# A change to a kernel

A Trainium2 kernel in raw Bass. Each change is traced through the code before it is run; then its result is given, and at the end why.

## The inputs

From the reference program:

~~~python
kernel_name = 'mk_adaln_ffn_d2_seqx_r4_25aa64'
~~~

The reference program's inputs, by name, type and shape:

~~~text
x: float32 [32, 64, 1024]
itok_B_0_15: int32 [32]
L0_cond_weight: float32 [16, 1024, 1024]
L0_ffn_W_base: float32 [1024, 1024]
L0_ffn_b_base: float32 [1024]
L0_ffn_W_router: float32 [8, 1024]
L0_ffn_lora_A: float32 [8, 16, 1024]
L0_ffn_lora_B: float32 [8, 1024, 16]
L1_cond_weights: float32 [16, 64, 64]
L1_ffn_up: float32 [16, 64, 256]
L1_ffn_down: float32 [16, 256, 64]
L1_ffn_perm: int32 [1024]
~~~

## The kernel

This version passes the check below. Parts that the changes do not touch are left out, as marked.

~~~python
from contextlib import ExitStack
import concourse.bass as bass
from concourse import mybir
F32 = mybir.dt.float32
F32R = mybir.dt.float32r
I32 = mybir.dt.int32
ALU = mybir.AluOpType
ACT = mybir.ActivationFunctionType
AX_X = mybir.AxisListType.X
P = 128
SEQS, TOK, D = 32, 64, 1024
IDS = 16
EXPERTS, RANK = 8, 16
HEADS, HD, HIDDEN = 16, 64, 256
ER = EXPERTS * RANK
AR = ER + EXPERTS
KT = D // P
SQ = 32
PAIRS = SEQS // 2
GSEQ = 8
GP = GSEQ // 2
GROUPS = SEQS // GSEQ
GT = GSEQ * TOK
STEPS = KT
LAST = GROUPS * STEPS
XBUF = 4
HALF = D // 2
BIG = -3.0e38
SEQ_BITS = 5
CS = KT // 2
SPLIT_ORDER = (0, 1, 4, 2, 3, 5, 6, 7)
C_SLOT = 13
GATHERS = range(PAIRS // 4, PAIRS // 4 + KT)
def build(nc, xT, x_seq, ids, adapters, w_base, b_base, lora_a_router, lora_b, mix, up, down, perm, out):
    ctx = ExitStack()
    with ctx:
        def sem(name):
            return ctx.enter_context(nc.semaphore(name))
        start = (nc.sbuf_base + P - 1) // P * P
        used = [0]
        def region(kib):
            used[0] += int(kib * 1024)
            return start + used[0] - int(kib * 1024)
        def at(offset, name, shape, dt=F32):
            return nc.alloc_sbuf_tensor_at(name, shape, dt, offset=offset)
        weights_at = region(64)
        ring = at(weights_at, "ring", [P, KT, 2, D])
        base_t = at(weights_at, "base_t", [P, KT, 2, KT, P], F32R)
        c_at = region(64)
        c_all = at(c_at, "c_all", [P, KT, SEQS * TOK])
        c_lo = at(c_at, "c_lo", [P, KT, SEQS * TOK], F32R)
        split_at = region(32)
        base_rows = at(split_at, "base_rows", [P, KT, KT, P])
        c_hi = at(split_at, "c_hi", [P, KT, GT], F32R)
        b_hi = at(split_at + 4 * 4096, "b_hi", [P, KT, P], F32R)
# ... lines 56 to 62 left out
        x_in_at = region(8)
        x_in = at(x_in_at, "x_in", [P, 2, 2, KT, TOK])
        up_raw = at(x_in_at, "up_raw", [P, HIDDEN])
        up_hi = at(x_in_at + 2048, "up_hi", [P, HIDDEN], F32R)
# ... lines 67 to 107 left out
        perm_sb = at(region(0.03125), "perm_sb", [P, KT], I32)
        row_in = at(region(0.03125), "row_in", [P, KT], I32)
        row_out = at(region(0.03125), "row_out", [P, KT], I32)
        ids_sb = at(region(0.125), "ids_sb", [1, SEQS], I32)
        order = at(region(0.625), "order", [1, 5, SEQS], I32)
        ahead = at(region(0.03125), "ahead", [P, EXPERTS])
        score, first, second, rest, mixw = small[:5]
        m1, m2, gap, th, best1, best2, w1, w2 = (
            (small[5] if i < 4 else small[6])[:, 2 * (i % 4):2 * (i % 4) + 1] for i in range(8))
        assert used[0] <= nc.sbuf_usable_end - start
        wide = [ctx.enter_context(nc.psum_tensor(f"wide{i}", [P, 2, GT], F32)) for i in range(2)]
        bank4 = ctx.enter_context(nc.psum_tensor("bank4", [P, GT], F32))
        y_wide = ctx.enter_context(nc.psum_tensor("y_wide", [P, 2, GT], F32))
        bank7 = ctx.enter_context(nc.psum_tensor("bank7", [P, GT], F32))
        banks = [wide[i // 2][:, i % 2, :] for i in range(4)] + \
            [bank4[:, :], y_wide[:, 0, :], y_wide[:, 1, :], bank7[:, :]]
        acc = [banks[0:2], banks[2:4]]
        turn_ps, router_ps, hw_ps = banks[4:6], banks[6], banks[7]
        base_ps = [banks[4:6], banks[2:4]]
        b_ps = banks[0:2]
        sorted_ps = banks[7]
        u_ps, c_ps, d_ps = banks[0:4], banks[4], banks[7]
        y_ps = y_wide[:, :, 0:GT // 2].rearrange("f z (p t) -> f p z t", t=TOK)
        second_ps, tr_ps, last_hw_ps, last_d_ps = banks[7], banks[5], banks[5], banks[4]
        half_ps = banks[3]
        ids_in, sort_ids_in, perm_in, ar_in, b_in, bias_in, mix_in, up_in = (
            sem(n) for n in ("ids_in", "sort_ids_in", "perm_in", "ar_in", "b_in", "bias_in", "mix_in", "up_in"))
        base_in = [sem(f"base_in{j}") for j in range(KT)]
        x_in_in = [sem(f"x_in_in{i}") for i in range(2)]
        slot_in = [[sem(f"slot_in{z}_{k}") for k in range(KT)] for z in range(2)]
        xres_in = [sem(f"xres_in{i}") for i in range(XBUF)]
        stored = sem("stored")
        down_in = [sem(f"down_in{i}") for i in range(2)]
        waited = sem("waited")
        mix_ready, mix_begun, down_begun, half_kept = (
            sem(n) for n in ("mix_ready", "mix_begun", "down_begun", "half_kept"))
        ident_ok, consts, number_ok, sorting, placed_ok, sorted_done, order_ok = (
            sem(n) for n in ("ident_ok", "consts", "number_ok", "sorting", "placed_ok", "sorted_done", "order_ok"))
        loads_ok = sem("loads_ok")
        rows_ok, row_in_step, row_out_step = (sem(n) for n in ("rows_ok", "row_in_step", "row_out_step"))
        b_tr, b_hi_ok, b_ok, base_tr, base_turned, base_hi_ok, base_ok = (
            sem(n) for n in ("b_tr", "b_hi_ok", "b_ok", "base_tr", "base_turned", "base_hi_ok", "base_ok"))
        block_done, c_tok_ok, turn_done, c_pair_ok, c_kept, last_kept = (
            sem(n) for n in ("block_done", "c_tok_ok", "turn_done", "c_pair_ok", "c_kept", "last_kept"))
        router_done, gap_ok, tanh_ok, chain, hw_ok, hw_tr_done, hw_t_ok = (
            sem(n) for n in ("router_done", "gap_ok", "tanh_ok", "chain", "hw_ok", "hw_tr_done", "hw_t_ok"))
# ... lines 154 to 160 left out
        bias_rows = b_base.rearrange("(d a) -> d a", a=1)
        def over_steps(eng, step, first=2):
            for j in range(first):
                step(0, j)
            with eng.Fori(0, GROUPS - 1) as g:
                for j in range(first, STEPS + first):
                    step(g + j // STEPS, j % STEPS)
            for j in range(first, STEPS):
                step(GROUPS - 1, j)
        def last_seqs(eng):
            return [eng.value_load(order[0:1, 2, (z + 1) * PAIRS - 1:(z + 1) * PAIRS], min_val=0, max_val=SEQS - 1)
                    for z in range(2)]
        def c_bank(g, j):
            return second_ps if early(g, j, 2) and j == 1 else c_ps
        def early(g, j, n):
            return isinstance(g, int) and g * STEPS + j < n
        def halved(g, j):
            return not late(g, j, XBUF)
        def late(g, j, n):
            return isinstance(g, int) and g * STEPS + j >= LAST - n
        def act_of(g, j):
            return act_last if late(g, j, 3) and j % 2 == 1 else act_sb
        def d_bank(g, j):
            return last_d_ps if late(g, j, 1) else d_ps
        def y_split(g, j):
            return (y_hi_last, y_lo_last) if late(g, j, 1) else (y_hi, y_lo)
        def c_hi_of(g, part):
            if part == 0:
                return c_hi_slots[:, bass.ds((g % 2) * (C_SLOT * GT), 2 * GT)].rearrange("p (k t) -> p k t", t=GT)
            return c_hi[:, part * KT // CS:(part + 1) * KT // CS, :]
        def c_hi_row(g, k):
            if k < KT // CS:
                return c_hi_slots[:, bass.ds((g % 2) * (C_SLOT * GT) + k * GT, GT)]
            return c_hi[:, k, :]
        def hw_slot(g):
            return bass.ds((g % 2) * GT, GT)
        block = ctx.enter_context(nc.Block(no_gpsimd_drain=True))
        @block.sync
        def _(sp):
            sp.dma_start(perm_sb[:, :], perm).then_inc(perm_in, 16)
            sp.dma_start(my_id[:, :], ids.rearrange("(s a) -> s a", a=1)).then_inc(sort_ids_in, 16)
            sp.dma_start(ids_sb[:, :], ids.rearrange("(a s) -> a s", a=1)).then_inc(ids_in, 16)
            sp.wait_ge(order_ok, 1)
            def of_order(row, t, z, most):
                return sp.value_load(order[0:1, row, bass.ds(t + z * PAIRS, 1)], min_val=0, max_val=most)
            def first_x():
                for z in range(2):
                    sp.dma_start(x_in[:, 0, z, :, :], x_seq[bass.ds(of_order(2, 0, z, SEQS - 1), 1), :, :, :]
                                 .rearrange("a p k t -> p (a k) t")).then_inc(x_in_in[0], 16)
            def load_pair(t):
                if isinstance(t, int) and t == 0:
                    first = of_order(1, 0, 0, IDS - 1)
                    for k in range(KT):
                        sp.dma_start(ring[:, k, 0, :], adapters[bass.ds(first, 1), k * P:(k + 1) * P, :]
                                     .rearrange("a p o -> p (a o)")).then_inc(slot_in[0][k], 16)
                    return
                which = [of_order(1, t, z, IDS - 1) for z in range(2)]
                changed = [of_order(3, t, z, 1) for z in range(2)]
                def rows(z, k):
                    sp.dma_start(ring[:, k, z, :], adapters[bass.ds(which[z], 1), k * P:(k + 1) * P, :]
                                 .rearrange("a p o -> p (a o)")).then_inc(slot_in[z][k], 16)
                def rows_of(lists):
                    for k in range(KT):
                        sp.wait_ge(block_done, (t - 1) * KT + k + 1)
                        for z in lists:
                            rows(z, k)
                if isinstance(t, int) and t == 1:
                    with sp.If(changed[0]):
                        for k in range(KT):
                            rows(1, k)
                            sp.wait_ge(block_done, k + 1)
                            rows(0, k)
                    with sp.Else():
                        for k in range(KT):
                            rows(1, k)
                    return
                with sp.If(changed[0]):
                    with sp.If(changed[1]):
                        rows_of((0, 1))
                    with sp.Else():
                        rows_of((0,))
                with sp.Else():
                    with sp.If(changed[1]):
                        rows_of((1,))
            first_x()
            load_pair(0)
            load_pair(1)
            with sp.Fori(1, PAIRS // 2) as i:
                load_pair(i * 2)
                load_pair(i * 2 + 1)
            def load_up(j):
                for head in range(2):
                    sp.dma_start(up_raw[head * HD:(head + 1) * HD, :],
                                 up[:, (2 * j + head) * HIDDEN:(2 * j + head + 1) * HIDDEN]).then_inc(up_in, 16)
            def load_down(j):
                sp.dma_start(down_sb[:, j % 2, :, :, :], down[:, 2 * j:2 * j + 2, :, :]).then_inc(down_in[j % 2], 16)
            def load_mix(g, p):
                which = [sp.value_load(ids_sb[0:1, bass.ds(g * GSEQ + 2 * p + z, 1)], min_val=0, max_val=IDS - 1)
                         for z in range(2)]
                for z in range(2):
                    sp.dma_start(mix_sb[z * TOK:(z + 1) * TOK, bass.ds(g % 2, 1), p, :],
                                 mix[bass.ds(which[z], 1), :, :].rearrange("a c d -> c a d")).then_inc(mix_in, 16)
            sp.wait_ge(ids_in, 16)
            for p in range(GP):
                load_mix(0, p)
            sp.wait_ge(block_done, PAIRS * KT)
            load_up(0)
            load_down(0)
            load_down(1)
            def step(g, j):
                g1, j1 = g + (j + 1) // STEPS, (j + 1) % STEPS
                sp.wait_ge(up_ok, g * STEPS + j + 1)
                load_up(j1)
                if 2 <= j < 2 + GP and not (isinstance(g, int) and g == GROUPS - 1):
                    if j == 2:
                        sp.wait_ge(mix_ready, g + 1)
                    load_mix(g + 1, j - 2)
                sp.wait_ge(d_done, g * STEPS + j)
                load_down(j1)
            sp.wait_ge(up_ok, 1)
            load_up(1)
            with sp.Fori(0, GROUPS - 1) as g:
                for j in range(1, STEPS + 1):
                    step(g + j // STEPS, j % STEPS)
# ... lines 285 to 287 left out
        def _(pool):
            def on_its_own():
                pool.sem_inc(waited, 1)
            def gather(dst, table, rows, signal):
                pool.indirect_dma_start(dst, None, table, bass.IndirectOffsetOnAxis(ap=rows, axis=0)) \
                    .then_inc(signal, 16)
            def next_row(rows, stepped, j, n):
                pool.tensor_scalar(rows[:, j:j + 1], rows[:, j:j + 1], 1, None, ALU.add).then_inc(stepped, 1)
                pool.wait_ge(stepped, n + 1)
                on_its_own()
            pool.iota(spots[:, 0:2 * SEQS], pattern=[[0, 2], [1, SEQS]], base=0, channel_multiplier=0,
                      allow_small_or_imprecise_dtypes=True).then_inc(number_ok, 1)
            pool.iota(spots[:, 2 * SEQS:4 * SEQS], pattern=[[0, 2], [-1, SEQS]], base=SEQS - 1, channel_multiplier=0,
                      allow_small_or_imprecise_dtypes=True).then_inc(number_ok, 1)
            pool.iota(sooner[:, :], pattern=[[-1, SEQS]], base=SEQS, channel_multiplier=0,
                      allow_small_or_imprecise_dtypes=True).then_inc(number_ok, 1)
            pool.iota(my_number[:, :], pattern=[[0, 1]], base=0, channel_multiplier=1,
                      allow_small_or_imprecise_dtypes=True).then_inc(number_ok, 1)
            pool.memset(ones[:, :], 1.0).then_inc(number_ok, 1)
            pool.memset(ident[:, :], 0.0).then_inc(ident_ok, 1)
            pool.wait_ge(ident_ok, 1)
            pool.affine_select(out=ident[:, :], in_=ident[:, :], compare_op=ALU.not_equal, fill=1.0, base=0,
                               pattern=[[-1, P]], channel_multiplier=1).then_inc(ident_ok, 1)
            pool.iota(ahead[:, :], pattern=[[-1, EXPERTS]], base=EXPERTS, channel_multiplier=0,
                      allow_small_or_imprecise_dtypes=True).then_inc(consts, 1)
            pool.sem_inc(c_kept, 2)
            pool.wait_ge(perm_in, 16)
            for j in range(KT):
                gather(base_rows[:, j, :, :].rearrange("p k o -> p (k o)"), w_base, perm_sb[:, j:j + 1], base_in[j])
            def keep_pair(t):
                seqs = [pool.value_load(order[0:1, 2, bass.ds(t + z * PAIRS, 1)], min_val=0, max_val=SEQS - 1)
                        for z in range(2)]
                pool.wait_ge(c_pair_ok, t * 2 + 2)
                on_its_own()
                for z in range(2):
                    pool.tensor_copy(c_all[:, :, bass.ds(seqs[z] * TOK, TOK)], c_pair[:, :, z * TOK:(z + 1) * TOK]) \
                        .then_inc(c_kept, 1)
            pool.wait_ge(order_ok, 1)
            for t in range(PAIRS - 1):
                keep_pair(t)
                if t in GATHERS:
                    j = t - GATHERS[0]
                    gather(b_rows[:, j, :], lora_b, perm_sb[:, j:j + 1], b_in)
                    gather(bias[:, j:j + 1], bias_rows, perm_sb[:, j:j + 1], bias_in)
            pool.wait_ge(rows_ok, 2)
            for s in range(XBUF):
                next_row(row_in, row_in_step, s, s)
                gather(xres[:, s, :], x_rows, row_in[:, s:s + 1], xres_in[s])
            def store(g, j, src):
                pool.indirect_dma_start(out_rows, bass.IndirectOffsetOnAxis(ap=row_out[:, j:j + 1], axis=0),
                                        src, None).then_inc(stored, 16)
            def finish(g, j):
                b, nj = j % XBUF, (j + XBUF) % STEPS
                next_row(row_out, row_out_step, j, g * STEPS + j)
                refills = not late(g, j, XBUF)
                if refills:
                    next_row(row_in, row_in_step, nj, g * STEPS + j + XBUF)
                pool.wait_ge(fin_ok, g * STEPS + j + 1)
                on_its_own()
                if refills:
                    gather(xres[:, b, :], x_rows, row_in[:, nj:nj + 1], xres_in[b])
                store(g, j, out_sb[:, :] if refills else xres[:, b, :])
            with pool.Fori(0, GROUPS - 1) as g:
                for j in range(STEPS):
                    finish(g, j)
            for j in range(STEPS):
                finish(GROUPS - 1, j)
            pool.wait_ge(stored, LAST * 16)
        @block.tensor
        def _(pe):
            def transposes(dst, srcs, signal):
                for i, src in enumerate(srcs):
                    last = pe.transpose(dst[i // 4][:, (i % 4) * P:(i % 4 + 1) * P], src, ident[:, :])
                last.then_inc(signal, 1)
            def landings(t):
                return [pe.value_load(order[0:1, 4, bass.ds(t + z * PAIRS, 1)], min_val=16, max_val=16 * PAIRS)
                        for z in range(2)]
            def adapter_blocks(i, half, ks, landed):
                for k in ks:
                    if k == 0:
                        pe.wait_ge(x_in_in[half], i * 32 + 32)
                    for z in range(2):
                        pe.wait_ge(slot_in[z][k], landed[z])
                    for h in range(2):
                        for z in range(2):
                            last = pe.matmul(acc[half][h][z * TOK:(z + 1) * TOK, :], x_in[:, half, z, k, :],
                                             ring[:, k, z, h * HALF:(h + 1) * HALF],
                                             start=(k == 0), stop=(k == KT - 1), skip_group_check=True)
                    last.then_inc(block_done, 1)
            def twin_blocks(ks):
                for k in ks:
                    if k == 0:
                        pe.wait_ge(x_in_in[0], 32)
                    pe.wait_ge(slot_in[0][k], 16)
                    for h in range(2):
                        for z in range(2):
                            last = pe.matmul(acc[0][h][z * TOK:(z + 1) * TOK, :], x_in[:, 0, z, k, :],
                                             ring[:, k, 0, h * HALF:(h + 1) * HALF],
                                             start=(k == 0), stop=(k == KT - 1), skip_group_check=True)
                    last.then_inc(block_done, 1)
            def turn(t):
                pe.wait_ge(c_tok_ok, 2)
                transposes(turn_ps, [c_tok[:, k * P:(k + 1) * P] for k in range(KT)], turn_done)
            def router(t):
                pe.wait_ge(c_pair_ok, t * 2 + 2)
                for k in range(KT):
                    for z in range(2):
                        toks = slice(z * TOK, (z + 1) * TOK)
                        last = pe.matmul(router_ps[toks, 0:AR], c_pair[:, k, toks], ar_sb[:, k, :],
                                         start=(k == 0), stop=(k == KT - 1), skip_group_check=True)
                last.then_inc(router_done, 1)
            def turn_hw(t):
                pe.wait_ge(hw_ok, t + 1)
                for z in range(2):
                    half = slice(z * ER // 2, (z + 1) * ER // 2)
                    last = pe.matmul(hw_ps[half, 0:P], hw[:, half], ident[:, :], start=True, stop=True,
                                     skip_group_check=True)
                last.then_inc(hw_tr_done, 1)
            def turn_base(j):
                pe.wait_ge(base_in[j], 16)
                if j >= 2:
                    pe.wait_ge(base_turned, j - 1)
                transposes(base_ps[j % 2], [base_rows[:, j, k, :] for k in range(KT)], base_tr)
            def pair(i, half):
                t = i * 2 + half
                landed = landings(t)
                adapter_blocks(i, half, range(0, 5), landed)
                turn_hw(t - 2)
                router(t - 1)
                adapter_blocks(i, half, range(5, 8), landed)
            pe.wait_ge(placed_ok, 1)
            pe.matmul(sorted_ps[:, 0:4 * SEQS], ones[:, :], placed[:, :], start=True, stop=True).then_inc(sorted_done, 1)
            pe.wait_ge(ident_ok, 2)
            for j in range(5):
                turn_base(j)
            for j in range(5, KT):
                twin_blocks([j - 5])
                turn_base(j)
            twin_blocks(range(KT - 5, KT))
            pe.wait_ge(loads_ok, 1)
            pe.wait_ge(base_turned, KT)
            pe.wait_ge(ar_in, 16)
            landed = landings(1)
            adapter_blocks(0, 1, range(0, 5), landed)
            router(0)
            adapter_blocks(0, 1, range(5, 8), landed)
            with pe.Fori(1, PAIRS // 2 - 1) as i:
                pair(i, 0)
                pair(i, 1)
            pair(PAIRS // 2 - 1, 0)
            landed = landings(PAIRS - 1)
            adapter_blocks(PAIRS // 2 - 1, 1, range(0, 5), landed)
            turn_hw(PAIRS - 3)
            router(PAIRS - 2)
            pe.wait_ge(b_in, KT * 16)
            transposes(b_ps, [b_rows[:, j, :] for j in range(KT)], b_tr)
            adapter_blocks(PAIRS // 2 - 1, 1, range(5, 8), landed)
            turn_hw(PAIRS - 2)
            turn(PAIRS - 1)
            router(PAIRS - 1)
            def base_leads(g, j, part):
                if part == 0 and not early(g, j, 3):
                    pe.wait_ge(x1_ok, g * STEPS + j)
                if j == 0:
                    pe.wait_ge(c_hi_ok, g * CS + part + 1)
                for k in range(part * KT // CS, (part + 1) * KT // CS):
                    for w in range(2):
                        pe.matmul(c_bank(g, j)[:, :], base_t[:, j, w, k, :],
                                  c_hi_row(g, k), start=(k == 0 and w == 0), stop=False)
            def base_lows(g, j, part):
                if j == 0:
                    pe.wait_ge(c_lo_ok, g * CS + part + 1)
                for k in range(part * KT // CS, (part + 1) * KT // CS):
                    last = pe.matmul(c_bank(g, j)[:, :], base_t[:, j, 0, k, :], c_lo[:, k, bass.ds(g * GT, GT)],
                                     start=False, stop=False)
                if j == STEPS - 1:
                    last.then_inc(part_used, 1)
            def base(g, j, part):
                base_leads(g, j, part)
                base_lows(g, j, part)
            def lora(g, j):
                if j == 0:
                    pe.wait_ge(hw_hi_ok, g + 1)
                pe.matmul(c_bank(g, j)[:, :], b_hi[:, j, :], hw_hi[:, hw_slot(g)], start=False, stop=False)
                pe.matmul(c_bank(g, j)[:, :], b_lo[:, j, :], hw_hi[:, hw_slot(g)], start=False, stop=False)
                if j == 0:
                    pe.wait_ge(hw_lo_ok, g + 1)
                pe.matmul(c_bank(g, j)[:, :], b_hi[:, j, :], hw_lo[:, bass.ds(g * GT, GT)],
                          start=False, stop=True).then_inc(c_done, 1)
            def to_tokens(j, ps):
                transposes([ps], [xres[:, j % XBUF, p * P:(p + 1) * P] for p in range(GP)], tr_done)
# ... lines 479 to 491 left out
            def up_heads(g, j):
# ... lines 493 to 495 left out
                for m in range(2):
                    if m == 1 and not early(g, j, 1) and not late(g, j, 3):
                        pe.wait_ge(half_kept, g * STEPS + j)
                    for n, (w, y) in enumerate(((up_hi, y_hi), (up_lo, y_hi), (up_hi, y_lo))):
# ... lines 500 to 522 left out
            def down_heads(g, j):
                pe.wait_ge(down_in[j % 2], (g * (STEPS // 2) + j // 2 + 1) * 16)
                if not late(g, j, 1):
                    pe.wait_ge(fin_ok, g * STEPS + j)
                for m in range(2):
                    pe.wait_ge(act_ok, (g * STEPS + j) * 4 + 2 * m + 2)
                    for head in range(2):
                        last = pe.matmul(d_bank(g, j)[head * HD:(head + 1) * HD, :], down_sb[:, j % 2, head, m, :],
                                         act_of(g, j)[:, 2 * m + head, :], start=(m == 0), stop=(m == 1),
                                         skip_group_check=True)
                last.then_inc(d_done, 1)
            def first_step():
                pe.wait_ge(base_ok, 1)
                for part in range(CS):
                    base_leads(0, 0, part)
                pe.wait_ge(base_ok, 2)
                pe.wait_ge(hw_t_ok, (PAIRS - 1) * 2)
                base_leads(0, 1, 0)
# ... lines 541 to 550 left out
            def second_step():
                lora(0, 1)
                pe.wait_ge(x1_ok, 1)
                to_tokens(0, tr_ps)
                base(0, 2, 0)
                mix_tokens(0, 0)
                base(0, 2, 1)
            def third_step():
                base(0, 2, 2)
                base(0, 2, 3)
                lora(0, 2)
                pe.wait_ge(y_ok, 1)
                mix_tokens(0, 1)
                up_heads(0, 0)
# ... lines 565 to 578 left out
            def step(g, j):
                if early(g, j, 1):
                    first_step()
                    return
                if early(g, j, 2):
                    second_step()
                    return
                if early(g, j, 3):
                    third_step()
                    return
                if early(g, j, 6) and j == 5:
                    pe.wait_ge(base_ok, KT)
                g1, j1 = (g, j - 1) if j >= 1 else (g - 1, STEPS - 1)
                g2, j2 = (g, j - 2) if j >= 2 else (g - 1, STEPS + j - 2)
                g3, j3 = (g, j - 3) if j >= 3 else (g - 1, STEPS + j - 3)
                for part in range(CS):
                    base(g, j, part)
# ... lines 596 to 599 left out
                down_halves(g3, j3)
                if not early(g1, j1, 1):
                    pe.wait_ge(y_ok, g * STEPS + j - 1)
                mix_tokens(g1, j1)
# ... lines 604 to 606 left out
        def _(act):
            act.dma_start(all_ids[:, :], ids.rearrange("(a s) -> a s", a=1).broadcast_to([SEQS, SEQS])) \
                .then_inc(sort_ids_in, 16)
            act.dma_start(ar_sb[:, :, :], lora_a_router.rearrange("(k p) e -> p k e", p=P)).then_inc(ar_in, 16)
            def out_of_acc(t, half):
                act.wait_ge(block_done, (t + 1) * KT)
                nc.scalar.copy(c_tok[:, 0:HALF], acc[half][0][:, :]).then_inc(c_tok_ok, 1)
            def turned(t):
                act.wait_ge(turn_done, 1)
                act.wait_ge(c_kept, t * 2 + 2)
                nc.scalar.copy(c_pair[:, 0:KT // 2, :], turn_ps[0][:, :].rearrange("p (k t) -> p k t", t=P)) \
                    .then_inc(c_pair_ok, 1)
            def keep_last(half, seqs):
                for z in range(2):
                    nc.scalar.copy(c_all[:, half * KT // 2:(half + 1) * KT // 2, bass.ds(seqs[z] * TOK, TOK)],
                                   turn_ps[half][:, :].rearrange("p (k z t) -> p k z t", z=2, t=TOK)[:, :, z, :]) \
                        .then_inc(last_kept, 1)
            def tanh(t):
                act.wait_ge(gap_ok, t + 1)
                nc.scalar.activation(th, gap, ACT.Tanh, scale=0.5).then_inc(tanh_ok, 1)
            def base_leading(j):
                act.wait_ge(block_done, (PAIRS - 1) * KT + j + 1)
                nc.scalar.copy(base_t[:, j, 0, :, :], base_rows[:, j, :, :]).then_inc(base_hi_ok, 1)
            def load_x(t, half):
                for z in range(2):
                    seq = act.value_load(order[0:1, 2, bass.ds(t + z * PAIRS, 1)], min_val=0, max_val=SEQS - 1)
                    act.dma_start(x_in[:, half, z, :, :],
                                  x_seq[bass.ds(seq, 1), :, :, :].rearrange("a p k t -> p (a k) t")) \
                        .then_inc(x_in_in[half], 16)
            def next_x(t, half):
                act.wait_ge(block_done, (t + 1) * KT)
                load_x(t + 2, half)
            for j in range(KT):
                if j == 5:
                    act.wait_ge(order_ok, 1)
                    load_x(1, 1)
                act.wait_ge(base_tr, j + 1)
                for h in range(2):
                    last = nc.scalar.copy(base_rows[:, j, h * KT // 2:(h + 1) * KT // 2, :],
                                          base_ps[j % 2][h][:, :].rearrange("p (k o) -> p k o", o=P))
                last.then_inc(base_turned, 1)
            for t in range(2):
                next_x(t, t)
                tanh(t)
            with act.Fori(1, PAIRS // 2 - 1) as i:
                for half in range(2):
                    next_x(i * 2 + half, half)
                    tanh(i * 2 + half)
            for j in range(0, 5):
                base_leading(j)
            tanh(PAIRS - 2)
            act.wait_ge(b_tr, 1)
            act.wait_ge(base_ok, 3)
            for h in range(2):
                last = nc.scalar.copy(b_hi[:, h * KT // 2:(h + 1) * KT // 2, :],
                                      b_ps[h][:, :].rearrange("p (j o) -> p j o", o=P))
            last.then_inc(b_hi_ok, 1)
            for j in range(5, 7):
                base_leading(j)
            seqs = last_seqs(act)
            out_of_acc(PAIRS - 1, 1)
            turned(PAIRS - 1)
            keep_last(0, seqs)
            def c_leading(g, part):
                ks = slice(part * KT // CS, (part + 1) * KT // CS)
                if part > 0 and not (isinstance(g, int) and g == 0):
                    act.wait_ge(part_used, (g - 1) * CS + part + 1)
                nc.scalar.copy(c_hi_of(g, part), c_all[:, ks, bass.ds(g * GT, GT)]).then_inc(c_hi_ok, 1)
            def hw_leading(g):
                nc.scalar.copy(hw_hi[:, hw_slot(g)], hw_t[:, bass.ds(g * GT, GT)]).then_inc(hw_hi_ok, 1)
            def gelu(g, j, i):
                act.wait_ge(u_done, (g * STEPS + j) * 2 + i // 2 + 1)
                nc.scalar.activation(act_of(g, j)[:, i, :], u_ps[i][:, :], ACT.Gelu).then_inc(act_ok, 1)
            def x1_tokens(way, x1_tok, ps):
                act.wait_ge(tr_done, way + 1)
                nc.scalar.copy(x1_tok[:, :], ps[:, :]).then_inc(x1_tok_ok, 1)
            def up_leading(g, j):
                act.wait_ge(up_in, (g * STEPS + j) * 32 + 32)
                nc.scalar.copy(up_hi[:, :], up_raw[:, :]).then_inc(up_hi_ok, 1)
            def y_leading(g, j):
                act.wait_ge(y_done, g * STEPS + j + 1)
                nc.scalar.copy(y_split(g, j)[0][:, :].rearrange("f (p z t) -> f p z t", z=2, t=TOK), y_ps)                     .then_inc(y_hi_ok, 1)
            def mix_here(g):
                act.wait_ge(mix_in, (g + 1) * (GSEQ * 16))
                nc.scalar.copy(mix_now[:, :, :], mix_sb[:, bass.ds(g % 2, 1), :, :].rearrange("c a p d -> c (a p) d")) \
                    .then_inc(mix_ready, 1)
            def step(g, j):
                g1, j1 = (g, j - 1) if j >= 1 else (g - 1, STEPS - 1)
                if early(g, j, 1):
                    act.wait_ge(base_ok, 5)
                    act.wait_ge(c_kept, PAIRS * 2)
                    act.wait_ge(last_kept, 4)
                    for part in range(CS):
                        c_leading(g, part)
                    tanh(PAIRS - 1)
                    base_leading(7)
                    up_leading(g, j)
                    act.wait_ge(base_ok, 6)
                    act.wait_ge(hw_t_ok, PAIRS * 2)
                    hw_leading(g)
                    mix_here(g)
                    return
                if early(g, j, 2):
                    x1_tokens(0, x1_tok, tr_ps)
                    y_leading(g1, j1)
                    return
                g2, j2 = (g, j - 2) if j >= 2 else (g - 1, STEPS + j - 2)
                splits = j == STEPS - 1 and not late(g, j, 1)
                if splits:
                    for part in range(1, CS):
                        c_leading(g + 1, part)
                gelu(g2, j2, 0)
                gelu(g2, j2, 1)
                if late(g, j, 1):
                    y_leading(g1, j1)
                    x1_tokens(1, x1_last, last_d_ps)
                gelu(g2, j2, 2)
                if not late(g, j, 1):
                    y_leading(g1, j1)
                if j == 0:
                    mix_here(g)
                gelu(g2, j2, 3)
                up_leading(g1, j1)
                if j == 5 and not late(g, j, STEPS):
                    hw_leading(g + 1)
                    if early(g, j, STEPS):
                        act.wait_ge(base_ok, KT)
                    c_leading(g + 1, 0)
            over_steps(act, step)
            y_leading(GROUPS - 1, STEPS - 1)
            for i in range(4):
                gelu(GROUPS - 1, STEPS - 2, i)
            up_leading(GROUPS - 1, STEPS - 1)
            for i in range(4):
                gelu(GROUPS - 1, STEPS - 1, i)
        @block.vector
        def _(dve):
            LINKS = 13
            n_sort = [0]
            def sorted_by(ins):
                n_sort[0] += 1
                ins.then_inc(sorting, 1)
                dve.wait_ge(sorting, n_sort[0])
            shift = float(1 << SEQ_BITS)
            dve.wait_ge(sort_ids_in, 32)
# ... lines 752 to 760 left out
            dve.wait_ge(sorted_done, 1)
            sorted_by(nc.vector.tensor_copy(lists[:, :], sorted_ps[0:1, 0:4 * SEQS]))
            sorted_by(nc.vector.tensor_scalar(order[:, 1, :], lists[:, 0:SEQS], SEQ_BITS, None, ALU.logical_shift_right))
            nc.vector.memset(equal[:, 0:1], 0.0)
# ... lines 765 to 772 left out
            back = dve.value_load(cut[0:1, 0:1], min_val=1, max_val=SEQS - 1)
            nc.vector.tensor_copy(order[:, 0, 0:PAIRS], lists[:, bass.ds(back + 2 * SEQS, PAIRS)])
            sorted_by(nc.vector.tensor_copy(order[:, 0, PAIRS:SEQS], lists[:, bass.ds(SEQS - back, PAIRS)]))
            nc.vector.tensor_scalar(order[:, 2, :], order[:, 0, :], SEQS - 1, None, ALU.bitwise_and)
            sorted_by(nc.vector.tensor_scalar(order[:, 1, :], order[:, 0, :], SEQ_BITS, None, ALU.logical_shift_right))
# ... lines 778 to 780 left out
            nc.vector.memset(order[:, 3, PAIRS:PAIRS + 1], 0)
            nc.vector.memset(order[:, 3, PAIRS + 1:PAIRS + 2], 1).then_inc(order_ok, 1)
            dve.wait_ge(order_ok, 1)
            sorted_by(nc.vector.tensor_copy(counts[:, 0, :, :], order[:, 3, :].rearrange("a (z t) -> a z t", z=2)))
            for n in range(4):
# ... lines 786 to 796 left out
            def out_of_acc(t, half):
                dve.wait_ge(block_done, (t + 1) * KT)
                nc.vector.tensor_copy(c_tok[:, HALF:D], acc[half][1][:, :]).then_inc(c_tok_ok, 1)
            def turn_pair(t, half):
                dve.wait_ge(block_done, (t + 1) * KT)
                dve.wait_ge(c_kept, t * 2 + 2)
                for q in range(P // SQ):
                    for r in range(P // SQ):
                        last = nc.vector.transpose(
                            c_pair[r * SQ:(r + 1) * SQ, :, q * SQ:(q + 1) * SQ],
                            wide[half][q * SQ:(q + 1) * SQ, :, :]
                            .rearrange("p h (k r f) -> p (h k) r f", k=KT // 2, f=SQ)[:, :, r, :])
                last.then_inc(c_pair_ok, 2)
            def turned(t):
                dve.wait_ge(turn_done, 1)
                dve.wait_ge(c_kept, t * 2 + 2)
                nc.vector.tensor_copy(c_pair[:, KT // 2:KT, :],
                                      turn_ps[1][:, :].rearrange("p (k t) -> p k t", t=P)) \
                    .then_inc(c_pair_ok, 1)
            def route(t):
                n = [0]
                def link(ins):
                    n[0] += 1
                    ins.then_inc(chain, 1)
                    dve.wait_ge(chain, t * LINKS + n[0])
# ... lines 822 to 848 left out
            def hw_turned(t, hw_ps=hw_ps):
                seqs = [dve.value_load(order[0:1, 2, bass.ds(t + z * PAIRS, 1)], min_val=0, max_val=SEQS - 1)
                        for z in range(2)]
                dve.wait_ge(hw_tr_done, t + 1)
                for z in range(2):
                    nc.vector.tensor_copy(hw_t[:, bass.ds(seqs[z] * TOK, TOK)], hw_ps[:, z * TOK:(z + 1) * TOK]) \
                        .then_inc(hw_t_ok, 1)
            def keep_last(half, seqs):
                for z in range(2):
                    nc.vector.tensor_copy(c_all[:, half * KT // 2:(half + 1) * KT // 2, bass.ds(seqs[z] * TOK, TOK)],
                                          turn_ps[half][:, :].rearrange("p (k z t) -> p k z t", z=2, t=TOK)[:, :, z, :]) \
                        .then_inc(last_kept, 1)
            def base_rest(j):
                dve.wait_ge(base_hi_ok, j + 1)
                nc.vector.tensor_tensor(base_t[:, j, 1, :, :], base_rows[:, j, :, :],
                                        base_t[:, j, 0, :, :].bitcast(F32), ALU.subtract).then_inc(base_ok, 1)
            def pair(t, half):
                turn_pair(t, half)
                hw_turned(t - 1)
                route(t)
# ... lines 869 to 893 left out
            def c_rest(g, part):
                ks = slice(part * KT // CS, (part + 1) * KT // CS)
                dve.wait_ge(c_hi_ok, g * CS + part + 1)
                nc.vector.tensor_tensor(c_lo[:, ks, bass.ds(g * GT, GT)], c_all[:, ks, bass.ds(g * GT, GT)],
                                        c_hi_of(g, part).bitcast(F32), ALU.subtract).then_inc(c_lo_ok, 1)
            def hw_rest(g):
                dve.wait_ge(hw_hi_ok, g + 1)
                nc.vector.tensor_tensor(hw_lo[:, bass.ds(g * GT, GT)], hw_t[:, bass.ds(g * GT, GT)],
                                        hw_hi[:, hw_slot(g)].bitcast(F32), ALU.subtract).then_inc(hw_lo_ok, 1)
            def layer0_out(g, j):
                b = j % XBUF
                dve.wait_ge(c_done, g * STEPS + j + 1)
                dve.wait_ge(xres_in[b], (g * (STEPS // XBUF) + j // XBUF + 1) * 16)
                nc.vector.scalar_tensor_tensor(out=xres[:, b, :], in0=c_bank(g, j)[:, :], scalar=bias[:, j:j + 1],
                                               in1=xres[:, b, :], op0=ALU.add, op1=ALU.add).then_inc(x1_ok, 1)
            def up_rest(g, j):
                dve.wait_ge(up_hi_ok, g * STEPS + j + 1)
                nc.vector.tensor_tensor(up_lo[:, :], up_raw[:, :], up_hi[:, :].bitcast(F32),
                                        ALU.subtract).then_inc(up_ok, 1)
            def y_rest(g, j):
                dve.wait_ge(y_hi_ok, g * STEPS + j + 1)
                y_hi, y_lo = y_split(g, j)
                nc.vector.tensor_tensor(y_lo[:, :].rearrange("f (p z t) -> f p z t", z=2, t=TOK), y_ps,
                                        y_hi[:, :].bitcast(F32).rearrange("f (p z t) -> f p z t", z=2, t=TOK),
                                        ALU.subtract).then_inc(y_ok, 1)
            def result(g, j):
                b, n = j % XBUF, g * STEPS + j
                to = xres[:, b, :] if late(g, j, XBUF) else out_sb[:, :]
                dve.wait_ge(d_done, n + 1)
                if early(g, j, 1):
                    dve.wait_ge(base_ok, 7)
                elif not late(g, j, XBUF):
                    dve.wait_ge(stored, n * 16)
                if halved(g, j):
                    nc.vector.tensor_tensor(xres[:, b, :], half_ps[:, :], xres[:, b, :], ALU.add).then_inc(half_kept, 1)
                    dve.wait_ge(half_kept, n + 1)
                nc.vector.tensor_tensor(to, d_bank(g, j)[:, :], xres[:, b, :], ALU.add).then_inc(fin_ok, 1)
            def x1_turned(g, j):
                b = j % XBUF
                dve.wait_ge(x1_ok, g * STEPS + j + 1)
                dve.wait_ge(y_done, g * STEPS + j)
                for q in range(P // SQ):
                    for f in range(P // SQ):
                        last = nc.vector.transpose(
                            x1_tok[q * SQ:(q + 1) * SQ, :].rearrange("p (c f) -> p c f", f=P)[:, :, f * SQ:(f + 1) * SQ],
                            xres[f * SQ:(f + 1) * SQ, b, :].rearrange("p (c q t) -> p c q t", c=GP, t=SQ)[:, :, q, :])
                last.then_inc(x1_tok_ok, 1)
# ... lines 941 to 991 left out
def kernel(x, itok_B_0_15, L0_cond_weight, L0_ffn_W_base, L0_ffn_b_base, L0_ffn_W_router, L0_ffn_lora_A,
# ... lines 993 to 1014 left out
    args = [nc.dram_tensor(f"{k}_dram", a.shape, mybir.dt.from_np(a.dtype), kind="ExternalInput").ap()
            for k, a in arrays.items()]
    out = nc.dram_tensor("out_dram", (D, SEQS * TOK), F32, kind="ExternalOutput").ap()
# ... lines 1018 to 1021 left out
~~~

## The check

Each version is built for the chip and then run in the instruction-level simulator with its race detector on. The run must end, and the outputs must be finite and agree with the reference within bounds. A version can fail by a data race, a semaphore race, a deadlock, NaN or inf, wrong values, a read of memory that it has not written, or a refusal by the build. The simulator fills memory that was never written with NaN and refuses most reads of bytes that still belong to an earlier tile.

## Change 1, to the kernel above

~~~diff
--- before.py
+++ after.py
@@ -30,6 +30,7 @@
 CS = KT // 2
 SPLIT_ORDER = (0, 1, 4, 2, 3, 5, 6, 7)
 C_SLOT = 13
+SOON = 5
 GATHERS = range(PAIRS // 4, PAIRS // 4 + KT)
 def build(nc, xT, x_seq, ids, adapters, w_base, b_base, lora_a_router, lora_b, mix, up, down, perm, out):
     ctx = ExitStack()
@@ -123,9 +124,11 @@
             [bank4[:, :], y_wide[:, 0, :], y_wide[:, 1, :], bank7[:, :]]
         acc = [banks[0:2], banks[2:4]]
         turn_ps, router_ps, hw_ps = banks[4:6], banks[6], banks[7]
-        base_ps = [banks[4:6], banks[2:4]]
+        base_ps = [banks[4:6], banks[2:4], banks[6:8]]
+        def base_set(j):
+            return base_ps[j % 3] if j < SOON else base_ps[0]
         b_ps = banks[0:2]
-        sorted_ps = banks[7]
+        sorted_ps = banks[0]
         u_ps, c_ps, d_ps = banks[0:4], banks[4], banks[7]
         y_ps = y_wide[:, :, 0:GT // 2].rearrange("f z (p t) -> f p z t", t=TOK)
         second_ps, tr_ps, last_hw_ps, last_d_ps = banks[7], banks[5], banks[5], banks[4]
@@ -203,17 +206,16 @@
             sp.wait_ge(order_ok, 1)
             def of_order(row, t, z, most):
                 return sp.value_load(order[0:1, row, bass.ds(t + z * PAIRS, 1)], min_val=0, max_val=most)
-            def first_x():
+            def first_pair():
+                seqs = [of_order(2, 0, z, SEQS - 1) for z in range(2)]
+                first = of_order(1, 0, 0, IDS - 1)
                 for z in range(2):
-                    sp.dma_start(x_in[:, 0, z, :, :], x_seq[bass.ds(of_order(2, 0, z, SEQS - 1), 1), :, :, :]
+                    sp.dma_start(x_in[:, 0, z, :, :], x_seq[bass.ds(seqs[z], 1), :, :, :]
                                  .rearrange("a p k t -> p (a k) t")).then_inc(x_in_in[0], 16)
+                for k in range(KT):
+                    sp.dma_start(ring[:, k, 0, :], adapters[bass.ds(first, 1), k * P:(k + 1) * P, :]
+                                 .rearrange("a p o -> p (a o)")).then_inc(slot_in[0][k], 16)
             def load_pair(t):
-                if isinstance(t, int) and t == 0:
-                    first = of_order(1, 0, 0, IDS - 1)
-                    for k in range(KT):
-                        sp.dma_start(ring[:, k, 0, :], adapters[bass.ds(first, 1), k * P:(k + 1) * P, :]
-                                     .rearrange("a p o -> p (a o)")).then_inc(slot_in[0][k], 16)
-                    return
                 which = [of_order(1, t, z, IDS - 1) for z in range(2)]
                 changed = [of_order(3, t, z, 1) for z in range(2)]
                 def rows(z, k):
@@ -242,8 +244,7 @@
                 with sp.Else():
                     with sp.If(changed[1]):
                         rows_of((1,))
-            first_x()
-            load_pair(0)
+            first_pair()
             load_pair(1)
             with sp.Fori(1, PAIRS // 2) as i:
                 load_pair(i * 2)
@@ -312,8 +313,10 @@
                       allow_small_or_imprecise_dtypes=True).then_inc(consts, 1)
             pool.sem_inc(c_kept, 2)
             pool.wait_ge(perm_in, 16)
-            for j in range(KT):
+            def gather_base(j):
                 gather(base_rows[:, j, :, :].rearrange("p k o -> p (k o)"), w_base, perm_sb[:, j:j + 1], base_in[j])
+            for j in range(SOON):
+                gather_base(j)
             def keep_pair(t):
                 seqs = [pool.value_load(order[0:1, 2, bass.ds(t + z * PAIRS, 1)], min_val=0, max_val=SEQS - 1)
                         for z in range(2)]
@@ -322,6 +325,10 @@
                 for z in range(2):
                     pool.tensor_copy(c_all[:, :, bass.ds(seqs[z] * TOK, TOK)], c_pair[:, :, z * TOK:(z + 1) * TOK]) \
                         .then_inc(c_kept, 1)
+            pool.wait_ge(block_done, KT // 2)
+            on_its_own()
+            for j in range(SOON, KT):
+                gather_base(j)
             pool.wait_ge(order_ok, 1)
             for t in range(PAIRS - 1):
                 keep_pair(t)
@@ -405,9 +412,9 @@
                 last.then_inc(hw_tr_done, 1)
             def turn_base(j):
                 pe.wait_ge(base_in[j], 16)
-                if j >= 2:
-                    pe.wait_ge(base_turned, j - 1)
-                transposes(base_ps[j % 2], [base_rows[:, j, k, :] for k in range(KT)], base_tr)
+                if j >= 3:
+                    pe.wait_ge(base_turned, j - 2 if j < SOON else j)
+                transposes(base_set(j), [base_rows[:, j, k, :] for k in range(KT)], base_tr)
             def pair(i, half):
                 t = i * 2 + half
                 landed = landings(t)
@@ -418,19 +425,20 @@
             pe.wait_ge(placed_ok, 1)
             pe.matmul(sorted_ps[:, 0:4 * SEQS], ones[:, :], placed[:, :], start=True, stop=True).then_inc(sorted_done, 1)
             pe.wait_ge(ident_ok, 2)
-            for j in range(5):
+            for j in range(SOON):
                 turn_base(j)
-            for j in range(5, KT):
-                twin_blocks([j - 5])
-                turn_base(j)
-            twin_blocks(range(KT - 5, KT))
+            twin_blocks(range(KT))
             pe.wait_ge(loads_ok, 1)
-            pe.wait_ge(base_turned, KT)
+            pe.wait_ge(base_turned, SOON)
             pe.wait_ge(ar_in, 16)
             landed = landings(1)
-            adapter_blocks(0, 1, range(0, 5), landed)
+            adapter_blocks(0, 1, range(0, 3), landed)
+            turn_base(5)
+            adapter_blocks(0, 1, range(3, 5), landed)
             router(0)
+            turn_base(6)
             adapter_blocks(0, 1, range(5, 8), landed)
+            turn_base(7)
             with pe.Fori(1, PAIRS // 2 - 1) as i:
                 pair(i, 0)
                 pair(i, 1)
@@ -636,18 +644,23 @@
             def next_x(t, half):
                 act.wait_ge(block_done, (t + 1) * KT)
                 load_x(t + 2, half)
-            for j in range(KT):
-                if j == 5:
-                    act.wait_ge(order_ok, 1)
-                    load_x(1, 1)
+            def base_copied(j):
                 act.wait_ge(base_tr, j + 1)
                 for h in range(2):
                     last = nc.scalar.copy(base_rows[:, j, h * KT // 2:(h + 1) * KT // 2, :],
-                                          base_ps[j % 2][h][:, :].rearrange("p (k o) -> p k o", o=P))
+                                          base_set(j)[h][:, :].rearrange("p (k o) -> p k o", o=P))
                 last.then_inc(base_turned, 1)
-            for t in range(2):
-                next_x(t, t)
-                tanh(t)
+            for j in range(SOON):
+                base_copied(j)
+            act.wait_ge(order_ok, 1)
+            load_x(1, 1)
+            next_x(0, 0)
+            base_copied(5)
+            base_copied(6)
+            tanh(0)
+            next_x(1, 1)
+            base_copied(7)
+            tanh(1)
             with act.Fori(1, PAIRS // 2 - 1) as i:
                 for half in range(2):
                     next_x(i * 2 + half, half)
@@ -729,8 +742,7 @@
                 up_leading(g1, j1)
                 if j == 5 and not late(g, j, STEPS):
                     hw_leading(g + 1)
-                    if early(g, j, STEPS):
-                        act.wait_ge(base_ok, KT)
+                    act.wait_ge(base_ok, KT)
                     c_leading(g + 1, 0)
             over_steps(act, step)
             y_leading(GROUPS - 1, STEPS - 1)
~~~

### Trace

1. The diff, hunk by hunk.
- `SOON = 5` is a new constant.
- `base_ps` gains `banks[6:8]`. `base_set(j)` gives banks 4,5 / 2,3 / 6,7 / 4,5 / 2,3 for j=0..4, and 4,5 for j=5..7. `sorted_ps` moves from bank 7 to bank 0.
- SP: `first_x` and `load_pair(0)` merge into `first_pair`, with value loads ahead of the DMAs into `x_in[:, 0]` and `ring[:, k, 0]`.
- Pool: gathers 0..4 stay early. Gathers 5..7 follow `wait_ge(block_done, 4)` and write `base_rows[:, 5..7]`.
- PE: `turn_base` has new wait counts. Turns 5, 6 and 7 move into the second adapter pair. The `base_turned` wait of KT becomes 5.
- ACT: the copies become `base_copied`. Copies 5, 6 and 7 fall between `next_x` and `tanh`.
- ACT step: the `base_ok` wait of KT becomes unconditional at j=5.

2. `sorted_ps` in bank 0. The PE matmul writes it and increments `sorted_done`, and DVE copies it to `lists` under `sorted_by`, which waits on `sorting`. Turns 0..4 write only banks 4,5, 2,3 and 6,7, so none touches bank 0 while DVE reads it. The next writer of bank 0 is `twin_blocks`, behind `pe.wait_ge(x_in_in[0], 32)`. That DMA is issued after `sp.wait_ge(order_ok, 1)`, and DVE increments `order_ok` after the copy was waited on. The new location is ordered.

3. Bank reuse among turns 0..4. No wait applies for j<3, and these use three distinct pairs. j=3 waits `base_turned` 1 and reuses 4,5, which copy 0 has read. j=4 waits 2 and reuses 2,3, read by copy 1. Bank 7 no longer holds the sort result, so turn 2 without a wait does not collide with DVE. ACT reads through `base_set(j)` too, so both sides name the same pair.

4. Turns 5..7 all use banks 4,5. The waits are `j if j >= SOON`: 5, 6, 7. At `base_turned` 5 copies 0..4 are finished, including copy 3 from banks 4,5. Turn 6 follows copy 5 and turn 7 follows copy 6. The count has one incrementing engine, ACT, once per j, so no other increment can meet a wait.

5. Other users of the banks. `adapter_blocks(0, 1, ...)` writes banks 2,3 after `pe.wait_ge(base_turned, SOON)`, and copies 1 and 4 were the readers. `router(0)` writes bank 6 after the same wait, and copy 2 was its reader. `turn_hw(0)` writes bank 7 later still. `twin_blocks` writes banks 0,1, outside all the base sets. Turn 5 lies inside the open accumulation of banks 2,3. The Trainium skill's PSUM page limits the clearing of written bits to the bank written, so banks 4,5 do not disturb it. Turn 6 lies after `router(0)` has closed its group.

6. Does anything order copy 7's read of banks 4,5 before the next write there? PE now never waits for `base_turned` 8. The next printed writer is `turn(PAIRS - 1)`, after `pe.wait_ge(c_tok_ok, 2)`. One of those two increments comes from ACT's `out_of_acc`, issued after copy 7 on the same queue, and both increments are needed. ACT is strict FIFO by the Trainium skill's TensorE page. The code already lets the last of two ACT copies signal for both. This closes.

7. Copy 7's write of `base_rows[:, 7]` and its readers. `base_leading(7)` reads it on ACT, and `base_rest` reads it on DVE after `base_hi_ok`. Formerly PE's wait for KT carried the order into `block_done`. Now copy 7 is followed by `tanh(1)`, whose `tanh_ok` increment comes later on ACT. The DVE wait on it is in the left-out part of `route`. Even without that link, ACT passes `act.wait_ge(base_ok, 3)` between the two, and DVE raises `base_ok` only behind `base_hi_ok` from ACT copies issued after copy 7; for DVE's read, `base_hi_ok` comes from an ACT instruction behind copy 7. Copies 5 and 6 are covered by PE's waits of 6 and 7 and by later `block_done`. No unordered pair follows from the printed lines.

8. Pool and a possible cycle. `block_done` 4 needs four twin blocks, hence `x_in_in[0]` 32 and `slot_in[0][0..3]` 16, from SP after `order_ok`. The sort needs the iotas and `ones`, issued earlier on Pool. It needs nothing behind the new wait. Twin blocks also follow turns 0..4, which need `base_in[0..4]` and ACT's copies 0..1; both are issued before. Gathers 5..7 then write rows nobody has read yet. Each has its own `base_in[j]`, and `perm_sb` was waited for.

9. PE against ACT by hand.
- ACT: copies 0..4, `order_ok`, `load_x(1,1)`, then `next_x(0,0)` waits `block_done` 8, which the twin blocks supply.
- PE: blocks 9..11, then turn 5 (`base_in[5]` 16, `base_turned` 5), `base_tr` 6. ACT copy 5 takes it to 6.
- PE: blocks 12, 13, then `router(0)` waits `c_pair_ok` 2. DVE's `turn_pair(0)` needs `block_done` 8 and `c_kept` 2, the latter supplied by Pool's early `sem_inc(c_kept, 2)`.
- Turn 6 waits 6, copy 6 gives 7, and `tanh(0)` has `router(0)` behind it.
- PE: blocks 14..16, turn 7 waits 7, `base_tr` 8. ACT `next_x(1,1)` waits 16, then copy 7, then `tanh(1)`, which needs `router(1)` in `pair(1, 0)`.
- That pair waits `x_in_in[0]` 64, issued by `next_x(0,0)`, and `hw_ok` 1, which depends on `tanh(0)`. No cycle.
The middle and last trips of the loop are unchanged.

10. `first_pair`. `seqs` and `first` come from rows 2 and 1 of `order`, after `order_ok`. The DMAs and increments match the old ones: `x_in_in[0]` reaches 32, `slot_in[0][k]` 16. `load_pair` is now called with 1 or a register only, so the removed t=0 branch is not missed. For t=1, `rows(0, k)` still waits `block_done` k+1 before overwriting the twin slot.

11. The unconditional `act.wait_ge(base_ok, KT)`. `over_steps` passes a loop value for g from step 2, so `early(g, j, STEPS)` was false there and the old wait was not emitted. Can the new wait block? `base_ok` totals 8. ACT's own contribution is `base_leading(7)` in its first step, ahead of j=5. `result(0, 0)` already waits 7. The DVE position of the eighth `base_rest` is left out. PE's step 5 has a wait for KT under an integer test, and PE's own driver line is left out too, but `base(0, 7)` needs the eighth split in any case. In later groups the count is already 8. This added wait protects `c_leading(1, 0)` and looks satisfiable. The order of `base_rest` on DVE carries the remaining doubt.

12. The moved turns, late gathers and shared banks all have ordering lines. The riskiest access is copy 7, whose banks are closed by `pe.wait_ge(c_tok_ok, 2)` and whose row is closed by ACT order and later signals. The late `base_ok` wait comes next. The printed lines give no fault, so the forecast is that the version passes.

Verdict before the run: it passes the check (chance of passing: 85 in 100).

### Result

The version passed the check. It also gave the right result on a Trainium2 chip.

## Why change 1 passed

A near version failed with a data race:

~~~text
PsumBankConflict: PSUM bank conflict (core 0): PE WRITE(bank7) and the earlier DVE READ(bank7) both use PSUM bank 7, partitions 0-31, and nothing orders them: the earlier instruction is DVE instruction #6 and engine PE is only synchronized with DVE instructions through #5.
Prior Instruction I-5083 : DVE TensorCopy wait:S[sorted_done]>=1 out=[dt.int32@lists_80_set:[[128, 1], [1, 128]]] in=[dt.float32@bank7_set:[[512, 1], [1, 128]]]  update:S[sorting]++1
[cut]
~~~

From that version to this one:

~~~diff
--- before.py
+++ after.py
@@ -129,5 +129,5 @@
             return base_ps[j % 3] if j < SOON else base_ps[0]
         b_ps = banks[0:2]
-        sorted_ps = banks[7]
+        sorted_ps = banks[0]
         u_ps, c_ps, d_ps = banks[0:4], banks[4], banks[7]
         y_ps = y_wide[:, :, 0:GT // 2].rearrange("f z (p t) -> f p z t", t=TOK)
~~~

The place most likely to break was the third transpose target, `banks[6:8]`. `turn_base` waits on `base_turned` only from j=3, so turn 2 writes banks 6 and 7 behind only the waits for `placed_ok`, `ident_ok` and `base_in[0]` to `base_in[2]`. None of these follows DVE's read of the sort result.

The line that keeps it right is `sorted_ps = banks[0]`. Turns 0 to 4 use banks 4,5 / 2,3 / 6,7 / 4,5 / 2,3. The next writer of bank 0 is the first twin block, behind `pe.wait_ge(x_in_in[0], 32)`. SP issues those loads after `order_ok`, which DVE raises after the `sorted_by` wait on the copy.

The near version kept `sorted_ps = banks[7]`. Its message names the DVE TensorCopy into `lists` (I-5083) as the bank 7 read, and a PE write that is synchronized with DVE only through #5. The printed part does not name the PE instruction; turn 2 is the only write of bank 7 that fits, since the later ones come behind waits on later DVE work. In the kernel before the change, `base_ps` held only banks 4,5 and 2,3, and bank 7 was next written by `turn_hw(0)`, behind `hw_ok`.

The rule comes from the message and the Trainium skill's PSUM page: two engines on one bank and quadrant must be ordered, because accesses that meet raise a collision on the chip. The near version on a chip: not run.

The trace in hindsight. Steps 2 and 3 decided it: they moved the sort result out of turn 2's reach and ordered bank 0's next write. Step 3 is false in "No wait applies for j<3": `pe.wait_ge(base_in[j], 16)` applies to every j; only the `base_turned` wait is absent. Step 4 misquotes "`j if j >= SOON`"; the code is `j - 2 if j < SOON else j`, and its values 5, 6, 7 are right. Step 12 put copy 7 first among the risks, though the near run failed at bank 7. Step 7 leaned on the left-out part of `route`, and step 11 on left-out DVE placement of `base_rest`; the pass settles that the eighth split arrives and no race was reported there.

To carry over. When a rotation of PSUM banks gains a bank and its first uses carry no reuse wait, list every earlier user of that bank on another engine and find the wait that orders its last read before the new write.
